# A change to a kernel

A Trainium2 kernel in raw Bass. Each change is traced through the code before it is run; then its result is given, and at the end why.

## The inputs

From the reference program:

~~~python
kernel_name = 'mk_adj_resnorm_d2_adj_r2_a21315'
_drawn_inputs = setup_inputs
def setup_inputs(seed: int=0):
    np.random.seed(seed)
    _w = jnp.asarray
    def _rec_inputs():
        import jax
        import jax.numpy as jnp
        _gk = jax.random.key(seed)
        x = -0.000929 + 1 * jax.random.normal(jax.random.fold_in(_gk, 1), (4096, 128), jnp.float32)
        _a = jax.random.bernoulli(jax.random.fold_in(_gk, 2), 0.000976562, (4096, 4096))
        _af = _a.astype(jnp.float32)
        adj = _af
        return (x, adj)
    x, adj = _rec_inputs()
    def _L0_gnn_setup():
        import jax, jax.numpy as jnp
        import numpy as np
        N, D = (4096, 128)
        EDGE_PROB = 0.005
        COS_EPS = 1e-08
        key = jax.random.key(seed)
        kx, ka = jax.random.split(key)
        x = jax.random.normal(kx, (N, D), dtype=jnp.float32)
        adj = (jax.random.uniform(ka, (N, N)) < EDGE_PROB).astype(jnp.float32)
        return {'t': jnp.float32(0.0), 'x': x, 'adj': adj, 'alpha': jnp.float32(0.5), 'beta': jnp.float32(1.0)}
    _L0_gnn_all = _L0_gnn_setup()
    _L0_gnn_in = {k: v for k, v in _L0_gnn_all.items() if k in ('t', 'alpha', 'beta')}
    del _L0_gnn_all
    def _L1_gnn_setup():
        import jax, jax.numpy as jnp
        import numpy as np
        N = 8192
        IN_DIM = 128
        OUT_DIM = 128
        key = jax.random.key(seed)
        k1, k2, k3 = jax.random.split(key, 3)
        X = jax.random.normal(k1, (N, IN_DIM), dtype=jnp.float32)
        adjm = jax.random.uniform(k2, (N, N), dtype=jnp.float32)
        stdv = float(np.sqrt(2.0 / (IN_DIM + OUT_DIM)))
        weights = jax.random.uniform(k3, (IN_DIM, OUT_DIM), dtype=jnp.float32, minval=-stdv, maxval=stdv)
        return {'X': X, 'adjm': adjm, 'weights': weights}
    _L1_gnn_all = _L1_gnn_setup()
    _L1_gnn_in = {k: v for k, v in _L1_gnn_all.items() if k in ('weights',)}
    del _L1_gnn_all
    return {'x': x, 'adj': adj, 'L0_gnn_t': _L0_gnn_in['t'], 'L0_gnn_alpha': _L0_gnn_in['alpha'], 'L0_gnn_beta': _L0_gnn_in['beta'], 'L1_gnn_weights': _L1_gnn_in['weights']}
def setup_inputs(seed=0):
    import zlib
    import numpy as np
    out = dict(_drawn_inputs(seed))
    spreads = {}
    factors = {}
    for name, (base, spread) in spreads.items():
        noise = np.random.default_rng([zlib.crc32(name.encode()), seed]).standard_normal(out[name].shape)
        drawn = base * np.exp(spread * noise) if base else spread * noise
        out[name] = jnp.asarray(drawn.astype(out[name].dtype))
    for name, factor in factors.items():
        out[name] = (out[name] * factor).astype(out[name].dtype)
    return out
~~~

## The kernel

This version passes the check below. Parts that the changes do not touch are left out, as marked.

~~~python
from contextlib import ExitStack
import concourse.bass as bass
from concourse import mybir
ALU = mybir.AluOpType
ACT = mybir.ActivationFunctionType
AX = mybir.AxisListType
F32 = mybir.dt.float32
F16 = mybir.dt.float16
F8 = mybir.dt.float8e4
U8 = mybir.dt.uint8
U32 = mybir.dt.uint32
I32 = mybir.dt.int32
P = 128
K = 4
BANK = 512
BYTE_ONE = 64
BYTE_F8 = 2.0
XN_SCALE = 64.0
E_SCALE = 4096.0
X_SCALE = 4096.0
W_SCALE = 128.0
LN_EPS = 1e-5
MIN_NORM = 1e-8
LOWEST = -3.0e38
def two_layer_gnn(nc, x, adj, alpha, beta, weights, out):
    N, D = x.shape
    R = N // P
    B = R // K
    CH = 1024
    C = N // CH
    TC = CH // P
    H = N // BANK
    TH = BANK // P
    LAG = 3
    TB = 4
    EXP_ORDER = (2, 3, 0, 1)
    ATTEND_ORDER = (0, 4, 1, 5, 2, 6, 3, 7)
    X_ORDER = (0, 2, 1, 3)
    G = 4
    assert D == P and C == 4 and H == 8 and R == 32 and B == 8
    with ExitStack() as ctx:
        def sb(name, shape, dt):
            return ctx.enter_context(nc.sbuf_tensor(name, shape, dt))
        def psum(name, shape, dt):
            return ctx.enter_context(nc.psum_tensor(name, shape, dt))
        def sem(name):
            return ctx.enter_context(nc.semaphore(name))
        packT = sb("packT", [P, R, CH // K], U32)
        stage = sb("stage", [P, G, N // K], U32)
# ... lines 50 to 52 left out
        x_parts = sb("x_parts", [P, R, 2 * D], F16)
# ... lines 54 to 56 left out
        scores = sb("scores", [P, 2, N], F32)
        u = sb("u", [P, R, D], F32)
        eT_parts = sb("eT_parts", [P, TB, 2, BANK], F16)
        e_parts = sb("e_parts", [P, 2, 2, CH], F16)
        eTx = sb("eTx", [P, 2, 2, 2 * TC, P], F16)
        ident = sb("ident", [P, P], F32)
        col = sb("col", [P, 30], F32)
        packed = sb("packed", [P, 2, CH // K], U32)
        norm = sb("norm", [P, R], F32)
# ... lines 66 to 73 left out
        def c(n):
            return col[:, n:n + 1]
        alpha_c, beta_c, e_alpha, sigma, u_scale, abs_beta = (c(n) for n in range(6))
        neg_max = [c(6), c(29)]
        total, r_total, gain = (c(n) for n in range(7, 10))
# ... lines 79 to 87 left out
        ps_e = psum("ps_e", [P, 4, BANK], F32)
        ps_acc = psum("ps_acc", [P, BANK], F32)
        ps_at = psum("ps_at", [P, BANK], F32)
        x_loaded = [sem(f"x_loaded{q}") for q in range(C)]
# ... lines 92 to 107 left out
        sign_done = sem("sign_done")
# ... lines 109 to 120 left out
        u_init = sem("u_init")
        cast_done = sem("cast_done")
        pack_step = sem("pack_step")
        packed_done = sem("packed_done")
        adj_turned = sem("adj_turned")
# ... lines 126 to 130 left out
        e_turned = sem("e_turned")
        e_hi = sem("e_hi")
        e_lo = sem("e_lo")
        ex_hi = sem("ex_hi")
        ex_lo = sem("ex_lo")
        ex_turned = [sem(f"ex_turned{n}") for n in range(2)]
        attn_part = sem("attn_part")
        u_half = sem("u_half")
        attn_read = sem("attn_read")
        total_done = sem("total_done")
        deg_done = sem("deg_done")
        deg_root = sem("deg_root")
        dis_done = sem("dis_done")
# ... lines 144 to 176 left out
        attn_ps = [ps_acc[:, :], ps_e[:, 3, :]]
# ... lines 178 to 182 left out
        words = [adj_bytes[:, q, :].bitcast(U32).rearrange("p (i w) -> p i w", i=C) for q in range(2)]
        packed_f = [packed[:, q, :].bitcast(F32) for q in range(2)]
        stage8 = [stage[:, n, :].bitcast(F8).rearrange("p (b i k) -> p b i k", b=B, k=K) for n in range(G)]
        def score_bank(h, start):
            return ps_e[:, h - 2 if h < 4 else h - 4, :] if start and h % 4 >= 2 else ps_s[:, h % 2, :]
        block = ctx.enter_context(nc.Block())
        @block.sync
        def _(sp):
            sp.dma_start(x_b[:, 0:2, :], x_v[:, 0:2, :]).then_inc(x_loaded[0], 16)
            sp.dma_start(alpha_c, alpha.rearrange("(a o) -> a o", o=1).to_broadcast([P, 1])).then_inc(small_loaded, 16)
            sp.dma_start(beta_c, beta.rearrange("(a o) -> a o", o=1).to_broadcast([P, 1])).then_inc(small_loaded, 16)
            for q in range(1, C):
                sp.dma_start(x_b[:, 2 * q:2 * q + 2, :], x_v[:, 2 * q:2 * q + 2, :]).then_inc(x_loaded[q], 16)
            sp.dma_start(wts_early, weights).then_inc(w_loaded, 16)
            def land_piece(b, k, i):
                sp.dma_start(land[:, i, :], adj_v[b, k, :, i * CH:(i + 1) * CH]).then_inc(land_full[i], 16)
            def turn_ex(r, q, n):
                sp.wait_ge(ex_lo, 2 * r + (n + 1))
                sp.dma_start_transpose(eTx[:, q, n, :, :],
                                       e_parts[:, n, :, :].rearrange("p a j -> p (a j)")).wait_op(
                                           x_loaded[0], 16, "sem-ge").then_inc(ex_turned[n], 16)
            for i in range(C):
                land_piece(0, 0, i)
            for k in range(1, K):
                for i in range(C):
                    sp.wait_ge(cast_done, (k - 1) * C + i + 1)
                    land_piece(0, k, i)
                    if k == K - 1 and i == 1:
                        turn_ex(0, 0, 1)
                if k == K - 2:
                    turn_ex(0, 0, 0)
                if k == K - 1:
                    turn_ex(1, 1, 0)
            with sp.Fori(1, B) as b:
                for k in range(K):
                    r, q = b * K + (k - 3), (k + 1) % 2
                    for i in range(C):
                        sp.wait_ge(cast_done, b * (K * C) + ((k - 1) * C + i + 1))
                        land_piece(b, k, i)
                        if i == 1:
                            turn_ex(r, q, 1)
                    turn_ex(r + 1, 1 - q, 0)
            for r in (R - 3, R - 2, R - 1):
                turn_ex(r, r % 2, 1)
                if r < R - 1:
                    turn_ex(r + 1, (r + 1) % 2, 0)
            sp.wait_ge(e_turned, R * TB)
            sp.wait_ge(ex_lo, 2 * R)
            sp.dma_start(wts, weights).then_inc(w_loaded, 16)
            with sp.Fori(0, B - 1) as b:
                sp.wait_ge(out_done, b * K + K)
                sp.dma_start(out_v[b], u_b[:, b, :]).then_inc(out_stored, 16)
            for part, r in ((slice(0, 3 * D), R - 1), (slice(3 * D, 4 * D), R)):
                sp.wait_ge(out_done, r)
                sp.dma_start(out_v[B - 1, :, part], u_b[:, B - 1, part]).then_inc(out_stored, 16)
            sp.wait_ge(out_stored, 16 * (B + 1))
        @block.gpsimd
        def _(pool):
# ... lines 241 to 245 left out
            def unit_rows(q):
                pool.wait_ge(rnorm_done, q + 1)
                nc.gpsimd.tensor_tensor(
                    early[:, q * CH:(q + 1) * CH].rearrange("p (r d) -> p r d", d=D), x_keep[:, q * TC:(q + 1) * TC, :],
                    norm_r[:, q * TC:(q + 1) * TC].unsqueeze(2).to_broadcast([P, TC, D]),
                    ALU.mult).then_inc(xn_done[q], 1)
            def sign_block(r, q, first=False):
                if not first:
                    pool.wait_ge(s_done, r * H - H)
                nc.gpsimd.tensor_tensor(xn_signed[:, q, :, :], xn_parts[:, :, bass.ds(r * P, P)],
                                        sign_beta.unsqueeze(2).to_broadcast([P, 2, P]), ALU.mult).then_inc(signed, 1)
            def pack(r, q, first=False):
                pool.wait_ge(cast_done, r * C + C)
                if not first:
                    pool.wait_ge(adj_turned, r - 1)
                nc.gpsimd.tensor_tensor(packed[:, q, :], words[q][:, 0, :], words[q][:, 1, :],
                                        ALU.add).then_inc(pack_step, 1)
                pool.wait_ge(pack_step, 2 * r + 1)
                nc.gpsimd.tensor_tensor(packed[:, q, :], packed[:, q, :], words[q][:, 2, :],
                                        ALU.add).then_inc(pack_step, 1)
                pool.wait_ge(pack_step, 2 * r + 2)
                nc.gpsimd.tensor_tensor(packed[:, q, :], packed[:, q, :], words[q][:, 3, :],
                                        ALU.add).then_inc(packed_done, 1)
            def ex_high(r, q, n, first=False):
                pool.wait_ge(exp_done, r * C + (n + 1))
                if not first:
                    pool.wait_ge(ex_turned[n], r * 16)
                nc.gpsimd.tensor_scalar(e_parts[:, n, 0, :], scores[:, q, (n + 2) * CH:(n + 3) * CH], E_SCALE, 1.0,
                                        ALU.mult, ALU.mult).wait_op(sign_done, 1, "sem-ge").then_inc(ex_hi, 1)
            unit_rows(1)
            unit_rows(3)
            pool.wait_ge(sign_done, 1)
            pool.wait_ge(xnt_lo, 1)
            sign_block(0, 0, first=True)
            sign_block(1, 1, first=True)
            pool.wait_ge(scales_done, 1)
            for n, q in enumerate(X_ORDER):
                x_q, u_q = x_keep[:, q * TC:(q + 1) * TC, :], u[:, q * TC:(q + 1) * TC, :]
                x_both = x_parts[:, q * TC:(q + 1) * TC, :]
                nc.gpsimd.tensor_scalar(u_q, x_q, x_up, 1.0, ALU.mult, ALU.mult).then_inc(x_scaled, 1)
                nc.gpsimd.tensor_scalar(x_both[:, :, 0:D], x_q, x_up, 1.0, ALU.mult, ALU.mult).then_inc(x_hi, 1)
                pool.wait_ge(x_scaled, n + 1)
                pool.wait_ge(x_hi, n + 1)
                nc.gpsimd.tensor_tensor(x_both[:, :, D:2 * D], u_q, x_both[:, :, 0:D], ALU.subtract).then_inc(x_lo, 1)
                if n == 0:
                    pack(0, 0, first=True)
                    ex_high(0, 0, 0, first=True)
                    ex_high(0, 0, 1, first=True)
                if n == 2:
                    sign_block(2, 0)
            pack(1, 1, first=True)
            ex_high(1, 1, 0)
            ex_high(1, 1, 1)
            pool.wait_ge(sigma_done, 1)
            for n, q in enumerate(X_ORDER):
                pool.wait_ge(x_lo, n + 1)
                v = u[:, q * TC:(q + 1) * TC, :].rearrange("p r d -> p (r d)")
                nc.gpsimd.tensor_scalar(v, v, u_scale, 1.0, ALU.mult, ALU.mult).then_inc(u_init, 1)
            sign_block(3, 1)
            pack(2, 0)
            ex_high(2, 0, 0)
            ex_high(2, 0, 1)
            with pool.Fori(2, R - 3, 2) as r:
                sign_block(r + 2, 0)
                pack(r + 1, 1)
                ex_high(r + 1, 1, 0)
                ex_high(r + 1, 1, 1)
                sign_block(r + 3, 1)
                pack(r + 2, 0)
                ex_high(r + 2, 0, 0)
                ex_high(r + 2, 0, 1)
            pack(R - 1, 1)
            pool.wait_ge(dis_done, 1)
            for q in range(C):
                y_q = x_keep[:, q * TC:(q + 1) * TC, :]
                nc.gpsimd.tensor_tensor(y_q, y_q, norm_r[:, q * TC:(q + 1) * TC].unsqueeze(2).to_broadcast([P, TC, D]),
                                        ALU.mult).then_inc(y_done, 1)
                pool.wait_ge(y_done, q + 1)
                nc.gpsimd.tensor_scalar(y_parts[:, q * TC:(q + 1) * TC, 0, :], y_q, 1.0, 1.0,
                                        ALU.mult, ALU.mult).then_inc(y_hi, 1)
                if q < 2:
                    ex_high(R - 1, 1, q)
        @block.scalar
        def _(act):
            def squares(q):
                act.wait_ge(x_loaded[q], 16)
                nc.scalar.activation(early[:, q * CH:(q + 1) * CH],
                                     x_keep[:, q * TC:(q + 1) * TC, :].rearrange("p r d -> p (r d)"),
                                     ACT.Square).then_inc(squares_done, 1)
            def block_squares(q):
                act.wait_ge(x_loaded[q], 16)
                for r in range(q * TC, (q + 1) * TC):
                    ins = nc.scalar.activation(early[:, r * P:(r + 1) * P], x_keep[:, r, :], ACT.Square,
# ... lines 339 to 344 left out
            def cast(r, q, i, first=False):
                if not first:
                    act.wait_ge(packed_done, r - 1)
                act.wait_ge(land_full[i], r * 16 + 16)
                nc.scalar.activation(adj_bytes[:, q, i * CH:(i + 1) * CH], land[:, i, :], ACT.Copy,
                                     scale=float(BYTE_ONE >> i), accum_out=deg[:, i, bass.ds(r, 1)]).then_inc(cast_done, 1)
# ... lines 351 to 368 left out
            nc.scalar.activation(e_alpha, alpha_c, ACT.Exp, scale=-1.0).then_inc(alpha_exp, 1)
            act.wait_ge(scales_done, 1)
            cast(1, 1, 1, first=True)
            def exps(r, q, i):
                if i == EXP_ORDER[0]:
                    act.wait_ge(max_done, r + 1)
                piece = scores[:, q, i * CH:(i + 1) * CH]
                nc.scalar.activation(piece, piece, ACT.Exp, bias=neg_max[q], scale=abs_beta,
                                     accum_out=csum[:, q, i:i + 1]).then_inc(exp_done, 1)
            def e_high(r, b, start=False):
                act.wait_ge(e_turned, r * TB + (b + 1))
                if not start:
                    act.wait_ge(attn_part, r * H + (ATTEND_ORDER.index(b) + 1 - H))
                nc.scalar.activation(eT_parts[:, b, 0, :], ps_e[:, b % 2, :], ACT.Copy,
                                     scale=E_SCALE).then_inc(e_hi, 1)
            def row(r, q, start=False):
                for h in range(H):
                    if h % 2 == 0:
                        e_high(r, h // 2, start)
                    if h < C:
                        cast(r + 2, q, h)
                    else:
                        exps(r + 1, 1 - q, EXP_ORDER[h - C])
            exps(0, 0, 2)
            cast(1, 1, 2, first=True)
            exps(0, 0, 3)
            exps(0, 0, 0)
            cast(1, 1, 3, first=True)
            exps(0, 0, 1)
            row(0, 0, start=True)
            row(1, 1)
            with act.Fori(2, R - 3, 2) as r:
                row(r, 0)
                row(r + 1, 1)
            e_high(R - 2, 0)
            act.wait_ge(deg_done, 1)
            nc.scalar.activation(dis[:, :], dis[:, :], ACT.Sqrt).then_inc(deg_root, 1)
            e_high(R - 2, 1)
            nc.scalar.activation(table_loads[1], eps_c, ACT.Exp)
            for h in range(C, H):
                if h % 2 == 0:
                    e_high(R - 2, h // 2)
                exps(R - 1, 1, EXP_ORDER[h - C])
            for b in range(TB):
                e_high(R - 1, b)
                if b == 0:
                    nc.scalar.activation(table_loads[2], eps_c, ACT.Sqrt)
            def root(r, q, base):
                act.wait_ge(var_done, r + (base + 1))
                nc.scalar.activation(std[:, q:q + 1], var[q], ACT.Sqrt, bias=eps_c).then_inc(std_done, 1)
            def turned_out(r, n):
                act.wait_ge(x1_done, r + 1)
                nc.scalar.activation(u[:, r, :], x1_now[:, n, :], ACT.Copy).then_inc(x1_kept, 1)
                act.wait_ge(x1_turned, r + 1)
                nc.scalar.activation(x1t[:, n % 2, :], ps_s[:, n % 2, 0:P], ACT.Copy).then_inc(x1t_done, 1)
            def xw_high(r, n):
                act.wait_ge(xw_done, r + 1)
# ... lines 426 to 442 left out
            def sum_high(r, n):
                act.wait_ge(rows_done, r + (R + 1))
                nc.scalar.activation(summed[:, n % 2, :], ps_e[:, n, 0:D], ACT.Copy, scale=w_down).then_inc(hi_scaled, 1)
# ... lines 446 to 455 left out
        def _(dve):
# ... lines 457 to 478 left out
            def unit_rows(q):
                dve.wait_ge(rnorm_done, q + 1)
                nc.vector.tensor_tensor(
                    early[:, q * CH:(q + 1) * CH].rearrange("p (r d) -> p r d", d=D), x_keep[:, q * TC:(q + 1) * TC, :],
                    norm_r[:, q * TC:(q + 1) * TC].unsqueeze(2).to_broadcast([P, TC, D]),
                    ALU.mult).then_inc(xn_done[q], 1)
# ... lines 485 to 519 left out
            def store_adj(r):
                dve.wait_ge(adj_turned, r + 1)
                nc.vector.tensor_copy(packT[:, r, :], ps_at[:, 0:CH // K].bitcast(U32)).then_inc(adj_stored, 1)
            def mask(r, q, h, start=False):
                dve.wait_ge(s_done, r * H + (h + 1))
                if not start and h < TB:
                    dve.wait_ge(e_turned, r * TB + (h + 1 - 2 * TB))
                if not start and h >= TB:
                    dve.wait_ge(ex_lo, 2 * r + (h // 2 - 1 - 4))
                dve.wait_ge(cast_done, r * C + (h // 2 + 1))
                o = h * BANK
                nc.vector.tensor_tensor_reduce(
                    scores[:, q, o:o + BANK].rearrange("p (k q) -> p k q", k=K),
                    score_bank(h, r == 0 if start else False).rearrange("p (k q) -> p k q", k=K),
                    adj_bytes[:, q, o:o + BANK].rearrange("p (q k) -> p k q", k=K),
                    1.0 / (XN_SCALE * XN_SCALE * (BYTE_ONE >> (h // 2))), LOWEST, ALU.mult, ALU.max, cmax[:, q, h:h + 1]
                ).wait_op(sign_done, 1, "sem-ge").then_inc(scores_done, 1)
            def row_max(r, q):
                dve.wait_ge(scores_done, r * H + H)
                nc.vector.tensor_reduce(top, cmax[:, q, :], AX.X, ALU.max, negate=True).then_inc(top_done, 1)
                dve.wait_ge(top_done, r + 1)
                nc.vector.tensor_scalar(neg_max[q], top, abs_beta, None, ALU.mult).then_inc(max_done, 1)
            def e_low(r, b):
                dve.wait_ge(e_hi, r * TB + (b + 1))
                nc.vector.scalar_tensor_tensor(eT_parts[:, b, 1, :], ps_e[:, b % 2, :], E_SCALE,
                                               eT_parts[:, b, 0, :], ALU.mult, ALU.subtract).then_inc(e_lo, 1)
            def ex_low(r, q, n):
                dve.wait_ge(ex_hi, 2 * r + (n + 1))
                nc.vector.scalar_tensor_tensor(e_parts[:, n, 1, :], scores[:, q, (n + 2) * CH:(n + 3) * CH], E_SCALE,
                                               e_parts[:, n, 0, :], ALU.mult, ALU.subtract).then_inc(ex_lo, 1)
            def attn_add(r, q):
                dve.wait_ge(attn_part, r * H + H)
                dve.wait_ge(total_done, 3 * r + 3)
                nc.vector.scalar_tensor_tensor(u[:, r, :], attn_ps[q][:, 0:D], gain, u[:, r, :],
                                               ALU.mult, ALU.add).then_inc(u_half, 1)
                dve.wait_ge(u_half, r + 1)
                nc.vector.scalar_tensor_tensor(u[:, r, :], attn_ps[q][:, D:2 * D], gain, u[:, r, :],
                                               ALU.mult, ALU.add).then_inc(attn_read, 1)
            def total_step(r, q, n, start=False):
                if n == 0:
                    dve.wait_ge(exp_done, r * C + C)
                    ins = nc.vector.tensor_reduce(total, csum[:, q, :], AX.X, ALU.add)
                elif n == 1:
                    dve.wait_ge(total_done, 3 * r + 1)
                    ins = nc.vector.reciprocal(r_total, total)
                else:
                    dve.wait_ge(total_done, 3 * r + 2)
                    if not start:
                        dve.wait_ge(attn_read, r)
                    ins = nc.vector.tensor_scalar(gain, r_total, attn_scale, None, ALU.mult)
                ins.then_inc(total_done, 1)
# ... lines 571 to 586 left out
            def stage_block(r, n, pieces=range(C)):
                for i in pieces:
                    nc.vector.tensor_scalar(stage[:, n, i * CH // K:(i + 1) * CH // K], packT[:, r, :], i,
                                            BYTE_ONE * 0x01010101, ALU.logical_shift_left,
                                            ALU.bitwise_and).then_inc(staged, 1)
            def degrees(n):
                if n < C - 1:
                    link(nc.vector.scalar_tensor_tensor(dis[:, :], deg[:, n + 1, :], float(2 << n),
                                                        dis[:, :] if n else deg[:, 0, :], ALU.mult, ALU.add))
                if n == C - 2:
                    nc.vector.tensor_scalar(dis[:, :], dis[:, :], 1.0 / BYTE_ONE, 1.0,
                                            ALU.mult, ALU.max).then_inc(deg_done, 1)
                if n == C - 1:
                    dve.wait_ge(deg_root, 1)
                    link(nc.vector.reciprocal(dis[:, :], dis[:, :]))
                    nc.vector.tensor_scalar(norm_r[:, :], dis[:, :], x_up, None, ALU.mult).then_inc(dis_done, 1)
                    nc.vector.tensor_scalar(dis_out[:, :], dis[:, :], dif_scale, None, ALU.mult).then_inc(dis_done, 1)
            def y_low(q):
                dve.wait_ge(y_hi, q + 1)
                nc.vector.tensor_tensor(y_parts[:, q * TC:(q + 1) * TC, 1, :], x_keep[:, q * TC:(q + 1) * TC, :],
                                        y_parts[:, q * TC:(q + 1) * TC, 0, :], ALU.subtract).then_inc(y_lo, 1)
            def row(r, q, start=False, second=False, last_two=False):
                for h in range(H):
                    if last_two and h == 0:
                        degrees(0)
                        degrees(1)
                        degrees(2)
                    if last_two and h == 2:
                        degrees(3)
                    if h < C:
                        mask(r + 1, 1 - q, h + C, start)
                    elif not last_two:
                        mask(r + 2, q, h - C)
                    if last_two and h in (4, 5):
                        stage_block(0, 0, ((0, 1), (2, 3))[h % 2])
                    if h % 2 == 0:
                        e_low(r, h // 2)
                    if h == 1:
                        ex_low(r, q, 1)
                    if h == 3:
                        row_max(r + 1, 1 - q)
                    if h == 5 and not start:
                        if second:
                            dve.wait_ge(u_init, C)
                        attn_add(r - 1, 1 - q)
                    if h == 6:
                        store_adj(r)
                    if last_two and h == 6:
                        y_low(0)
                    if h == 7:
                        ex_low(r + 1, 1 - q, 0)
                    if last_two and h == 7:
                        stage_block(1, 1, (0, 1))
                    if h in (3, 4, 6):
                        total_step(r, q, (3, 4, 6).index(h), start)
            row(0, 0, start=True)
            row(1, 1, second=True)
            with dve.Fori(2, R - 3, 2) as r:
                row(r, 0)
                row(r + 1, 1)
            dve.wait_ge(cast_done, C * R)
            row(R - 2, 0, last_two=True)
            dve.wait_ge(adj_stored, R - 1)
            for h in range(H):
                if h % 2 == 0:
                    e_low(R - 1, h // 2)
                if h == 1:
                    ex_low(R - 1, 1, 1)
                if h in (0, 2, 4):
                    y_low(h // 2 + 1)
                if h == 0:
                    stage_block(1, 1, (2, 3))
                if h == 5:
                    attn_add(R - 2, 0)
                    store_adj(R - 1)
                    stage_block(2, 2)
                if h in (3, 4, 6):
                    total_step(R - 1, 1, (3, 4, 6).index(h))
            stage_block(3, 3)
            attn_add(R - 1, 1)
            dve.wait_ge(dis_done, 2)
            dve.wait_ge(adj_stored, R)
            def spread(r, q, base):
                dve.wait_ge(relu_done if base else sums_read, r + 1)
                nc.vector.bn_stats(stats[:, :], u[:, r, :]).wait_op(sign_done, 1, "sem-ge").then_inc(bn_done, 1)
                dve.wait_ge(bn_done, r + (base + 1))
                nc.vector.bn_aggr(mv[:, q, :], stats[:, :]).wait_op(sign_done, 1, "sem-ge").then_inc(var_done, 1)
            def head0(r, n, first=False):
                ps = sum_ps[n] if first else ps_e[:, n, :]
                nc.vector.scalar_tensor_tensor(u[:, r, :], ps[:, 0:D], dis_out[:, bass.ds(r, 1)], u[:, r, :],
# ... lines 677 to 739 left out
        def _(pe):
            pe.wait_ge(ident_done, 1)
            def keep_busy(n):
                for _ in range(n):
                    nc.tensor.matmul(ps_acc[:, 0:P], ident[:, :], ident[:, :], start=True, stop=True)
# ... lines 745 to 763 left out
            def turn_adj(r, q, first=False):
                if first:
                    pe.wait_ge(scales_done, 1)
                else:
                    pe.wait_ge(adj_stored, r)
                pe.wait_ge(packed_done, r + 1)
                for n in range(CH // K // P):
                    ins = nc.tensor.transpose(ps_at[:, n * P:(n + 1) * P], packed_f[q][:, n * P:(n + 1) * P],
                                              ident[:, :])
                ins.then_inc(adj_turned, 1)
            def cosines(r, q, h, start=False):
# ... lines 775 to 783 left out
                for part, other in ((0, 0), (0, 1), (1, 0)):
                    ins = nc.tensor.matmul(score_bank(h, start), xn_signed[:, q, part, :], xn_parts[:, other, o:o + BANK],
                                           start=(part == 0 and other == 0), stop=(part == 1))
                ins.then_inc(s_done, 1)
            def turn_e(r, q, b, start=False):
                if b % 2 == 0:
                    pe.wait_ge(exp_done, r * C + (EXP_ORDER.index(b // 2) + 1))
                if not (start and b < 2):
                    pe.wait_ge(e_lo, r * TB + (b - 1))
                for n in range(TH):
                    t = TH * b + n
                    ins = nc.tensor.transpose(ps_e[:, b % 2, n * P:(n + 1) * P], scores[:, q, t * P:(t + 1) * P],
                                              ident[:, :])
                ins.then_inc(e_turned, 1)
            def attend(r, q, k, start=False, early=False):
                b = ATTEND_ORDER[k]
                if b < TB:
                    pe.wait_ge(e_lo, r * TB + (b + 1))
                else:
                    pe.wait_ge(ex_turned[b // 2 - 2], r * 16 + 16)
                if k == 0 and not early:
                    pe.wait_ge(attn_read, r - 1)
                if start:
                    pe.wait_ge(x_lo, X_ORDER.index(b // 2) + 1)
                for n in range(TH):
                    t = TH * b + n
                    if b < TB:
                        hi, lo = (eT_parts[:, b, a, n * P:(n + 1) * P] for a in range(2))
                    else:
                        hi, lo = (eTx[:, q, b // 2 - 2, a * TC + t % TC, :] for a in range(2))
                    nc.tensor.matmul(attn_ps[q][:, 0:2 * D], hi, x_parts[:, t, :],
                                     start=(k == 0 and n == 0), stop=(k == H - 1 and n == TH - 1),
                                     skip_group_check=True)
                    ins = nc.tensor.matmul(attn_ps[q][:, 0:D], lo, x_parts[:, t, 0:D],
                                           start=False, stop=(k == H - 1 and n == TH - 1), skip_group_check=True)
                ins.then_inc(attn_part, 1)
            y_tiles = [y_parts[:, t, :, :] for t in range(R)]
            xw_tiles = [x_parts[:, t, :] for t in range(R)]
            def sums(r, i):
# ... lines 823 to 829 left out
                if i == C - 1:
                    ins.then_inc(rows_done, 1)
            def row(r, q, start=False, left=2, second=False):
                for h in range(H):
                    if h % 2 == 0:
                        turn_e(r, q, h // 2, start)
                    if h == 1:
                        turn_adj(r, q, start)
                    if h < C and left >= 1:
                        cosines(r + 1, 1 - q, h + C)
                    elif h >= C and left >= 2:
                        cosines(r + 2, q, h - C)
                    if h >= LAG:
                        attend(r, q, h - LAG, start, start or second)
                    elif not start:
                        attend(r - 1, 1 - q, h + H - LAG, second)
                    if left == 0 and h >= 1:
                        sums((h - 1) % 2, (h - 1) // 2)
# ... lines 848 to 920 left out
_INS = ["x", "adj", "L0_gnn_alpha", "L0_gnn_beta", "L1_gnn_weights"]
def kernel(**inputs):
# ... lines 923 to 928 left out
    for name in _INS:
        a = _np.ascontiguousarray(inputs[name])
        arrays[f"in_{name}"] = a
        args.append(nc.dram_tensor(f"in_{name}", a.shape, _mybir.dt.from_np(a.dtype), kind="ExternalInput").ap())
    res = nc.dram_tensor("out_0", (4096, 128), _mybir.dt.float32, kind="ExternalOutput").ap()
# ... lines 934 to 937 left out
~~~

## The check

Each version is built for the chip and then run in the instruction-level simulator with its race detector on. The run must end, and the outputs must be finite and agree with the reference within bounds. A version can fail by a data race, a semaphore race, a deadlock, NaN or inf, wrong values, a read of memory that it has not written, or a refusal by the build. The simulator fills memory that was never written with NaN and refuses most reads of bytes that still belong to an earlier tile. The race detector takes semaphore waits and drains, with what follows from them, as order. Queue order serves between TensorE's matmuls and transposes, except in the row-tile case below; on another engine it does not order a compute instruction's write after an earlier compute instruction's read, whatever the distance. It also counts as data races, when nothing orders them, two engines on one PSUM bank and 32-partition quadrant, reads included; two matmuls from different row tiles of one tiling mode into one bank and quadrant; and two Pool instructions in which different Q7 cores both read or both write the same 16 partitions, the cores being counted from each operand's start partition. A wait on an engine's compute instruction covers its earlier compute instructions. Most reads of SBUF or PSUM bytes last written under another tensor's name are refused, padding included.

## Change 1, to the kernel above

~~~diff
--- before.py
+++ after.py
@@ -32,10 +32,14 @@
     H = N // BANK
     TH = BANK // P
     LAG = 3
-    TB = 4
-    EXP_ORDER = (2, 3, 0, 1)
-    ATTEND_ORDER = (0, 4, 1, 5, 2, 6, 3, 7)
-    X_ORDER = (0, 2, 1, 3)
+    TB = 3
+    EXP_ORDER = (2, 3, 1, 0)
+    TURN_ORDER = (2, 0, 1)
+    ATTEND_ORDER = (2, 4, 5, 0, 6, 1, 7, 3)
+    X_ORDER = (1, 2, 0, 3)
+    DMA_BANKS = ((4, 5), (6, 7), (3,))
+    DMA_PIECE = {4: 0, 5: 0, 6: 1, 7: 1, 3: 2}
+    X = len(DMA_BANKS)
     G = 4
     assert D == P and C == 4 and H == 8 and R == 32 and B == 8
     with ExitStack() as ctx:
@@ -57,8 +61,9 @@
         scores = sb("scores", [P, 2, N], F32)
         u = sb("u", [P, R, D], F32)
         eT_parts = sb("eT_parts", [P, TB, 2, BANK], F16)
-        e_parts = sb("e_parts", [P, 2, 2, CH], F16)
+        e_parts = sb("e_parts", [P, 5, 2, BANK], F16)
         eTx = sb("eTx", [P, 2, 2, 2 * TC, P], F16)
+        attn_sb = sb("attn_sb", [P, 2 * D], F32)
         ident = sb("ident", [P, P], F32)
         col = sb("col", [P, 30], F32)
         packed = sb("packed", [P, 2, CH // K], U32)
@@ -133,10 +138,11 @@
         e_lo = sem("e_lo")
         ex_hi = sem("ex_hi")
         ex_lo = sem("ex_lo")
-        ex_turned = [sem(f"ex_turned{n}") for n in range(2)]
+        ex_turned = [sem(f"ex_turned{n}") for n in range(X)]
         attn_part = sem("attn_part")
-        u_half = sem("u_half")
         attn_read = sem("attn_read")
+        attn_half = sem("attn_half")
+        attn_added = sem("attn_added")
         total_done = sem("total_done")
         deg_done = sem("deg_done")
         deg_root = sem("deg_root")
@@ -183,6 +189,14 @@
         words = [adj_bytes[:, q, :].bitcast(U32).rearrange("p (i w) -> p i w", i=C) for q in range(2)]
         packed_f = [packed[:, q, :].bitcast(F32) for q in range(2)]
         stage8 = [stage[:, n, :].bitcast(F8).rearrange("p (b i k) -> p b i k", b=B, k=K) for n in range(G)]
+        ex_tiles = [[eTx[:, q, 0, :, :], eTx[:, q, 1, :, :],
+                     stage[:, G - 1, q * (BANK // 1):(q + 1) * (BANK // 1)].bitcast(F16).rearrange(
+                         "p (t i) -> p t i", i=P)] for q in range(2)]
+        ex_parts = [e_parts[:, 0:2, :, :].rearrange("p n a j -> p (n a j)").rearrange("p (a j) -> p a j", a=2),
+                    e_parts[:, 2:4, :, :].rearrange("p n a j -> p (n a j)").rearrange("p (a j) -> p a j", a=2),
+                    e_parts[:, 4, :, :]]
+        def ex_from(q, n):
+            return scores[:, q, DMA_BANKS[n][0] * BANK:(DMA_BANKS[n][-1] + 1) * BANK]
         def score_bank(h, start):
             return ps_e[:, h - 2 if h < 4 else h - 4, :] if start and h % 4 >= 2 else ps_s[:, h % 2, :]
         block = ctx.enter_context(nc.Block())
@@ -197,18 +211,17 @@
             def land_piece(b, k, i):
                 sp.dma_start(land[:, i, :], adj_v[b, k, :, i * CH:(i + 1) * CH]).then_inc(land_full[i], 16)
             def turn_ex(r, q, n):
-                sp.wait_ge(ex_lo, 2 * r + (n + 1))
-                sp.dma_start_transpose(eTx[:, q, n, :, :],
-                                       e_parts[:, n, :, :].rearrange("p a j -> p (a j)")).wait_op(
-                                           x_loaded[0], 16, "sem-ge").then_inc(ex_turned[n], 16)
+                sp.wait_ge(ex_lo, X * r + (n + 1))
+                sp.dma_start_transpose(ex_tiles[q][n], ex_parts[n].rearrange("p a j -> p (a j)")).wait_op(
+                    x_loaded[0], 16, "sem-ge").then_inc(ex_turned[n], 16)
             for i in range(C):
                 land_piece(0, 0, i)
             for k in range(1, K):
                 for i in range(C):
                     sp.wait_ge(cast_done, (k - 1) * C + i + 1)
                     land_piece(0, k, i)
-                    if k == K - 1 and i == 1:
-                        turn_ex(0, 0, 1)
+                    if k == K - 1 and i in (1, 2):
+                        turn_ex(0, 0, i)
                 if k == K - 2:
                     turn_ex(0, 0, 0)
                 if k == K - 1:
@@ -219,15 +232,16 @@
                     for i in range(C):
                         sp.wait_ge(cast_done, b * (K * C) + ((k - 1) * C + i + 1))
                         land_piece(b, k, i)
-                        if i == 1:
-                            turn_ex(r, q, 1)
+                        if i in (1, 2):
+                            turn_ex(r, q, i)
                     turn_ex(r + 1, 1 - q, 0)
             for r in (R - 3, R - 2, R - 1):
                 turn_ex(r, r % 2, 1)
+                turn_ex(r, r % 2, 2)
                 if r < R - 1:
                     turn_ex(r + 1, (r + 1) % 2, 0)
             sp.wait_ge(e_turned, R * TB)
-            sp.wait_ge(ex_lo, 2 * R)
+            sp.wait_ge(ex_lo, X * R)
             sp.dma_start(wts, weights).then_inc(w_loaded, 16)
             with sp.Fori(0, B - 1) as b:
                 sp.wait_ge(out_done, b * K + K)
@@ -270,8 +284,15 @@
                 pool.wait_ge(exp_done, r * C + (n + 1))
                 if not first:
                     pool.wait_ge(ex_turned[n], r * 16)
-                nc.gpsimd.tensor_scalar(e_parts[:, n, 0, :], scores[:, q, (n + 2) * CH:(n + 3) * CH], E_SCALE, 1.0,
+                nc.gpsimd.tensor_scalar(ex_parts[n][:, 0, :], ex_from(q, n), E_SCALE, 1.0,
                                         ALU.mult, ALU.mult).wait_op(sign_done, 1, "sem-ge").then_inc(ex_hi, 1)
+            def attn_add(r):
+                pool.wait_ge(attn_read, r + 1)
+                nc.gpsimd.tensor_tensor(u[:, bass.ds(r, 1), :], u[:, bass.ds(r, 1), :], attn_sb[:, 0:D].unsqueeze(1),
+                                        ALU.add).wait_op(sign_done, 1, "sem-ge").then_inc(attn_half, 1)
+                pool.wait_ge(attn_half, r + 1)
+                nc.gpsimd.tensor_tensor(u[:, bass.ds(r, 1), :], u[:, bass.ds(r, 1), :], attn_sb[:, D:2 * D].unsqueeze(1),
+                                        ALU.add).wait_op(sign_done, 1, "sem-ge").then_inc(attn_added, 1)
             unit_rows(1)
             unit_rows(3)
             pool.wait_ge(sign_done, 1)
@@ -291,29 +312,40 @@
                     pack(0, 0, first=True)
                     ex_high(0, 0, 0, first=True)
                     ex_high(0, 0, 1, first=True)
+                    ex_high(0, 0, 2, first=True)
                 if n == 2:
                     sign_block(2, 0)
             pack(1, 1, first=True)
             ex_high(1, 1, 0)
             ex_high(1, 1, 1)
+            ex_high(1, 1, 2)
             pool.wait_ge(sigma_done, 1)
             for n, q in enumerate(X_ORDER):
                 pool.wait_ge(x_lo, n + 1)
                 v = u[:, q * TC:(q + 1) * TC, :].rearrange("p r d -> p (r d)")
                 nc.gpsimd.tensor_scalar(v, v, u_scale, 1.0, ALU.mult, ALU.mult).then_inc(u_init, 1)
+            pool.wait_ge(u_init, C)
             sign_block(3, 1)
             pack(2, 0)
+            attn_add(0)
             ex_high(2, 0, 0)
             ex_high(2, 0, 1)
+            ex_high(2, 0, 2)
             with pool.Fori(2, R - 3, 2) as r:
                 sign_block(r + 2, 0)
                 pack(r + 1, 1)
+                attn_add(r - 1)
                 ex_high(r + 1, 1, 0)
                 ex_high(r + 1, 1, 1)
+                ex_high(r + 1, 1, 2)
                 sign_block(r + 3, 1)
                 pack(r + 2, 0)
+                attn_add(r)
                 ex_high(r + 2, 0, 0)
                 ex_high(r + 2, 0, 1)
+                ex_high(r + 2, 0, 2)
+            pack(R - 1, 1)
+            attn_add(R - 3)
             pack(R - 1, 1)
             pool.wait_ge(dis_done, 1)
             for q in range(C):
@@ -323,8 +355,10 @@
                 pool.wait_ge(y_done, q + 1)
                 nc.gpsimd.tensor_scalar(y_parts[:, q * TC:(q + 1) * TC, 0, :], y_q, 1.0, 1.0,
                                         ALU.mult, ALU.mult).then_inc(y_hi, 1)
-                if q < 2:
+                if q < X:
                     ex_high(R - 1, 1, q)
+            attn_add(R - 2)
+            attn_add(R - 1)
         @block.scalar
         def _(act):
             def squares(q):
@@ -375,28 +409,37 @@
                 piece = scores[:, q, i * CH:(i + 1) * CH]
                 nc.scalar.activation(piece, piece, ACT.Exp, bias=neg_max[q], scale=abs_beta,
                                      accum_out=csum[:, q, i:i + 1]).then_inc(exp_done, 1)
-            def e_high(r, b, start=False):
-                act.wait_ge(e_turned, r * TB + (b + 1))
+            def e_high(r, n, start=False):
+                act.wait_ge(e_turned, r * TB + (n + 1))
                 if not start:
-                    act.wait_ge(attn_part, r * H + (ATTEND_ORDER.index(b) + 1 - H))
-                nc.scalar.activation(eT_parts[:, b, 0, :], ps_e[:, b % 2, :], ACT.Copy,
+                    act.wait_ge(attn_part, r * H + (ATTEND_ORDER.index(TURN_ORDER[n]) + 1 - H))
+                nc.scalar.activation(eT_parts[:, n, 0, :], ps_e[:, n, :], ACT.Copy,
                                      scale=E_SCALE).then_inc(e_hi, 1)
-            def row(r, q, start=False):
+            def attn_out(r, q, first=False):
+                act.wait_ge(attn_part, r * H + H)
+                act.wait_ge(total_done, 3 * r + 3)
+                if not first:
+                    act.wait_ge(attn_added, r)
+                nc.scalar.activation(attn_sb[:, :], attn_ps[q][:, 0:2 * D], ACT.Copy,
+                                     scale=gain).then_inc(attn_read, 1)
+            def row(r, q, start=False, second=False):
                 for h in range(H):
-                    if h % 2 == 0:
+                    if h in (0, 2, 4):
                         e_high(r, h // 2, start)
                     if h < C:
                         cast(r + 2, q, h)
                     else:
                         exps(r + 1, 1 - q, EXP_ORDER[h - C])
+                    if h == C - 1 and not start:
+                        attn_out(r - 1, 1 - q, second)
             exps(0, 0, 2)
             cast(1, 1, 2, first=True)
             exps(0, 0, 3)
+            exps(0, 0, 1)
+            cast(1, 1, 3, first=True)
             exps(0, 0, 0)
-            cast(1, 1, 3, first=True)
-            exps(0, 0, 1)
             row(0, 0, start=True)
-            row(1, 1)
+            row(1, 1, second=True)
             with act.Fori(2, R - 3, 2) as r:
                 row(r, 0)
                 row(r + 1, 1)
@@ -405,14 +448,17 @@
             nc.scalar.activation(dis[:, :], dis[:, :], ACT.Sqrt).then_inc(deg_root, 1)
             e_high(R - 2, 1)
             nc.scalar.activation(table_loads[1], eps_c, ACT.Exp)
+            attn_out(R - 3, 1)
             for h in range(C, H):
-                if h % 2 == 0:
-                    e_high(R - 2, h // 2)
+                if h == C:
+                    e_high(R - 2, 2)
                 exps(R - 1, 1, EXP_ORDER[h - C])
             for b in range(TB):
                 e_high(R - 1, b)
                 if b == 0:
                     nc.scalar.activation(table_loads[2], eps_c, ACT.Sqrt)
+            attn_out(R - 2, 0)
+            attn_out(R - 1, 1)
             def root(r, q, base):
                 act.wait_ge(var_done, r + (base + 1))
                 nc.scalar.activation(std[:, q:q + 1], var[q], ACT.Sqrt, bias=eps_c).then_inc(std_done, 1)
@@ -522,10 +568,10 @@
                 nc.vector.tensor_copy(packT[:, r, :], ps_at[:, 0:CH // K].bitcast(U32)).then_inc(adj_stored, 1)
             def mask(r, q, h, start=False):
                 dve.wait_ge(s_done, r * H + (h + 1))
-                if not start and h < TB:
-                    dve.wait_ge(e_turned, r * TB + (h + 1 - 2 * TB))
-                if not start and h >= TB:
-                    dve.wait_ge(ex_lo, 2 * r + (h // 2 - 1 - 4))
+                if not start and h in TURN_ORDER:
+                    dve.wait_ge(e_turned, r * TB + (TURN_ORDER.index(h) + 1 - 2 * TB))
+                if not start and h in DMA_PIECE:
+                    dve.wait_ge(ex_lo, r * X + (DMA_PIECE[h] + 1 - 2 * X))
                 dve.wait_ge(cast_done, r * C + (h // 2 + 1))
                 o = h * BANK
                 nc.vector.tensor_tensor_reduce(
@@ -539,22 +585,14 @@
                 nc.vector.tensor_reduce(top, cmax[:, q, :], AX.X, ALU.max, negate=True).then_inc(top_done, 1)
                 dve.wait_ge(top_done, r + 1)
                 nc.vector.tensor_scalar(neg_max[q], top, abs_beta, None, ALU.mult).then_inc(max_done, 1)
-            def e_low(r, b):
-                dve.wait_ge(e_hi, r * TB + (b + 1))
-                nc.vector.scalar_tensor_tensor(eT_parts[:, b, 1, :], ps_e[:, b % 2, :], E_SCALE,
-                                               eT_parts[:, b, 0, :], ALU.mult, ALU.subtract).then_inc(e_lo, 1)
+            def e_low(r, n):
+                dve.wait_ge(e_hi, r * TB + (n + 1))
+                nc.vector.scalar_tensor_tensor(eT_parts[:, n, 1, :], ps_e[:, n, :], E_SCALE,
+                                               eT_parts[:, n, 0, :], ALU.mult, ALU.subtract).then_inc(e_lo, 1)
             def ex_low(r, q, n):
-                dve.wait_ge(ex_hi, 2 * r + (n + 1))
-                nc.vector.scalar_tensor_tensor(e_parts[:, n, 1, :], scores[:, q, (n + 2) * CH:(n + 3) * CH], E_SCALE,
-                                               e_parts[:, n, 0, :], ALU.mult, ALU.subtract).then_inc(ex_lo, 1)
-            def attn_add(r, q):
-                dve.wait_ge(attn_part, r * H + H)
-                dve.wait_ge(total_done, 3 * r + 3)
-                nc.vector.scalar_tensor_tensor(u[:, r, :], attn_ps[q][:, 0:D], gain, u[:, r, :],
-                                               ALU.mult, ALU.add).then_inc(u_half, 1)
-                dve.wait_ge(u_half, r + 1)
-                nc.vector.scalar_tensor_tensor(u[:, r, :], attn_ps[q][:, D:2 * D], gain, u[:, r, :],
-                                               ALU.mult, ALU.add).then_inc(attn_read, 1)
+                dve.wait_ge(ex_hi, X * r + (n + 1))
+                nc.vector.scalar_tensor_tensor(ex_parts[n][:, 1, :], ex_from(q, n), E_SCALE,
+                                               ex_parts[n][:, 0, :], ALU.mult, ALU.subtract).then_inc(ex_lo, 1)
             def total_step(r, q, n, start=False):
                 if n == 0:
                     dve.wait_ge(exp_done, r * C + C)
@@ -605,7 +643,7 @@
                 dve.wait_ge(y_hi, q + 1)
                 nc.vector.tensor_tensor(y_parts[:, q * TC:(q + 1) * TC, 1, :], x_keep[:, q * TC:(q + 1) * TC, :],
                                         y_parts[:, q * TC:(q + 1) * TC, 0, :], ALU.subtract).then_inc(y_lo, 1)
-            def row(r, q, start=False, second=False, last_two=False):
+            def row(r, q, start=False, last_two=False):
                 for h in range(H):
                     if last_two and h == 0:
                         degrees(0)
@@ -619,16 +657,12 @@
                         mask(r + 2, q, h - C)
                     if last_two and h in (4, 5):
                         stage_block(0, 0, ((0, 1), (2, 3))[h % 2])
-                    if h % 2 == 0:
+                    if h in (0, 2, 4):
                         e_low(r, h // 2)
-                    if h == 1:
-                        ex_low(r, q, 1)
+                    if h in (1, 3):
+                        ex_low(r, q, (h + 1) // 2)
                     if h == 3:
                         row_max(r + 1, 1 - q)
-                    if h == 5 and not start:
-                        if second:
-                            dve.wait_ge(u_init, C)
-                        attn_add(r - 1, 1 - q)
                     if h == 6:
                         store_adj(r)
                     if last_two and h == 6:
@@ -640,7 +674,7 @@
                     if h in (3, 4, 6):
                         total_step(r, q, (3, 4, 6).index(h), start)
             row(0, 0, start=True)
-            row(1, 1, second=True)
+            row(1, 1)
             with dve.Fori(2, R - 3, 2) as r:
                 row(r, 0)
                 row(r + 1, 1)
@@ -648,22 +682,21 @@
             row(R - 2, 0, last_two=True)
             dve.wait_ge(adj_stored, R - 1)
             for h in range(H):
-                if h % 2 == 0:
+                if h in (0, 2, 4):
                     e_low(R - 1, h // 2)
-                if h == 1:
-                    ex_low(R - 1, 1, 1)
+                if h in (1, 3):
+                    ex_low(R - 1, 1, (h + 1) // 2)
                 if h in (0, 2, 4):
                     y_low(h // 2 + 1)
                 if h == 0:
                     stage_block(1, 1, (2, 3))
                 if h == 5:
-                    attn_add(R - 2, 0)
                     store_adj(R - 1)
                     stage_block(2, 2)
                 if h in (3, 4, 6):
                     total_step(R - 1, 1, (3, 4, 6).index(h))
+            dve.wait_ge(attn_added, R)
             stage_block(3, 3)
-            attn_add(R - 1, 1)
             dve.wait_ge(dis_done, 2)
             dve.wait_ge(adj_stored, R)
             def spread(r, q, base):
@@ -785,37 +818,38 @@
                     ins = nc.tensor.matmul(score_bank(h, start), xn_signed[:, q, part, :], xn_parts[:, other, o:o + BANK],
                                            start=(part == 0 and other == 0), stop=(part == 1))
                 ins.then_inc(s_done, 1)
-            def turn_e(r, q, b, start=False):
-                if b % 2 == 0:
+            def turn_e(r, q, n, start=False):
+                b = TURN_ORDER[n]
+                if n < 2:
                     pe.wait_ge(exp_done, r * C + (EXP_ORDER.index(b // 2) + 1))
-                if not (start and b < 2):
-                    pe.wait_ge(e_lo, r * TB + (b - 1))
-                for n in range(TH):
-                    t = TH * b + n
-                    ins = nc.tensor.transpose(ps_e[:, b % 2, n * P:(n + 1) * P], scores[:, q, t * P:(t + 1) * P],
+                if not start:
+                    pe.wait_ge(e_lo, r * TB + (n + 1 - TB))
+                for i in range(TH):
+                    t = TH * b + i
+                    ins = nc.tensor.transpose(ps_e[:, n, i * P:(i + 1) * P], scores[:, q, t * P:(t + 1) * P],
                                               ident[:, :])
                 ins.then_inc(e_turned, 1)
             def attend(r, q, k, start=False, early=False):
                 b = ATTEND_ORDER[k]
-                if b < TB:
-                    pe.wait_ge(e_lo, r * TB + (b + 1))
+                if b in TURN_ORDER:
+                    pe.wait_ge(e_lo, r * TB + (TURN_ORDER.index(b) + 1))
+                    hi, lo = (eT_parts[:, TURN_ORDER.index(b), a, :].rearrange("p (t i) -> p t i", i=P) for a in range(2))
                 else:
-                    pe.wait_ge(ex_turned[b // 2 - 2], r * 16 + 16)
+                    n = DMA_PIECE[b]
+                    pe.wait_ge(ex_turned[n], r * 16 + 16)
+                    width = TH * len(DMA_BANKS[n])
+                    hi, lo = (ex_tiles[q][n][:, a * width + TH * DMA_BANKS[n].index(b):, :] for a in range(2))
                 if k == 0 and not early:
                     pe.wait_ge(attn_read, r - 1)
                 if start:
                     pe.wait_ge(x_lo, X_ORDER.index(b // 2) + 1)
-                for n in range(TH):
-                    t = TH * b + n
-                    if b < TB:
-                        hi, lo = (eT_parts[:, b, a, n * P:(n + 1) * P] for a in range(2))
-                    else:
-                        hi, lo = (eTx[:, q, b // 2 - 2, a * TC + t % TC, :] for a in range(2))
-                    nc.tensor.matmul(attn_ps[q][:, 0:2 * D], hi, x_parts[:, t, :],
-                                     start=(k == 0 and n == 0), stop=(k == H - 1 and n == TH - 1),
+                for i in range(TH):
+                    t = TH * b + i
+                    nc.tensor.matmul(attn_ps[q][:, 0:2 * D], hi[:, i, :], x_parts[:, t, :],
+                                     start=(k == 0 and i == 0), stop=(k == H - 1 and i == TH - 1),
                                      skip_group_check=True)
-                    ins = nc.tensor.matmul(attn_ps[q][:, 0:D], lo, x_parts[:, t, 0:D],
-                                           start=False, stop=(k == H - 1 and n == TH - 1), skip_group_check=True)
+                    ins = nc.tensor.matmul(attn_ps[q][:, 0:D], lo[:, i, :], x_parts[:, t, 0:D],
+                                           start=False, stop=(k == H - 1 and i == TH - 1), skip_group_check=True)
                 ins.then_inc(attn_part, 1)
             y_tiles = [y_parts[:, t, :, :] for t in range(R)]
             xw_tiles = [x_parts[:, t, :] for t in range(R)]
@@ -831,7 +865,7 @@
                     ins.then_inc(rows_done, 1)
             def row(r, q, start=False, left=2, second=False):
                 for h in range(H):
-                    if h % 2 == 0:
+                    if h in (0, 2, 4):
                         turn_e(r, q, h // 2, start)
                     if h == 1:
                         turn_adj(r, q, start)
~~~

### Trace

1. Hunks in order.
 - Constants: TB 4→3, new `EXP_ORDER`, `TURN_ORDER`, `ATTEND_ORDER`, `X_ORDER`, `DMA_BANKS`, `DMA_PIECE`, X=3.
 - Buffers: `e_parts` becomes [P,5,2,512]; `attn_sb` [P,256] F32 is new.
 - Semaphores: `ex_turned` has three; `u_half` goes; `attn_half` and `attn_added` come.
 - Views: `ex_tiles` puts the third transposed piece in `stage` slot 3; `ex_parts` and `ex_from` are new.
 - Sync: `turn_ex` counts X per row, and n=2 is added.
 - Pool: `ex_high` gains a third piece; `attn_add` moves here; the tail gets `pack(R - 1, 1)` and `attn_add(R - 3)` in front of the existing `pack(R - 1, 1)`.
 - ScalarE: `e_high` uses ps_e banks 0 to 2; `attn_out` evacuates `attn_ps` into `attn_sb`.
 - VectorE: `mask`, `e_low` and `ex_low` are reindexed; its `attn_add` is removed; `dve.wait_ge(attn_added, R)` precedes `stage_block(3, 3)`.
 - TensorE: `turn_e` and `attend` are reindexed.

2. Shapes. `ex_parts[0]` is 2·2·512 = 2048 elements, viewed as [2,1024]; `DMA_BANKS[0]` covers 1024 scores, so they agree. Piece 2 is [2,512]. The third `ex_tiles` view takes 512 U32, or 1024 F16, which is 8 tiles of 128; q=1 ends at word 1024 = N//K. In `attend`, width is 8 for the pairs and 4 for bank 3, so `a*width + 4*index` selects the right half. These indices hold. SBUF growth per partition is 2 KiB for `e_parts` (8→10 KiB) plus 1 KiB for `attn_sb`, less 4 KiB for `eT_parts` (8→6 is 2 KiB).

3. Correction to step 2: `eT_parts` goes from 4·2·512·2 = 8 KiB to 6 KiB, a saving of 2 KiB, so the net growth is 1 KiB. That is small.

4. Do the exponent waits match the order? `EXP_ORDER` (2,3,1,0): `ex_high(r,q,2)` waits `exp_done` 4r+3, which covers chunk 1 with bank 3. `turn_e` n=0 (bank 2) waits 4r+3, n=1 (bank 0) waits 4r+4, and n=2 (bank 1) follows on the same queue. Each is covered.

5. Could the `eTx` or `stage` piece of row r+2 land while `attend(r)` reads? `turn_ex(r+2,q,0)` waits `ex_lo` 3(r+2)+1, issued by VectorE in row r+1 at h=7. At h=6 there, `total_step(r+1,…,2)` waits `attn_read` r+1, met only by `attn_out(r)` after `attn_part` 8r+8. TensorE has finished with the row by then. Pieces 1 and 2 come later still. At the end, `stage_block(3, 3)` sits behind `attn_added` 32.

6. Does Pool stall in the steady loop? For r=2: `sign_block(4)`, `pack(3)`, then `attn_add(1)` waits `attn_read` 2. `attn_out(1)` is in ScalarE `row(2)` at h=3, after `cast(4,…,3)`, which needs `packed_done` 3, supplied by the `pack(2)` before the loop. `attn_part` 16 comes from TensorE row 2 at h=2, whose bank-3 attend needs `ex_turned[2]` 32, from `ex_high(1,1,2)` issued earlier. `attn_out(1)` also needs `attn_added` 1, given by `attn_add(0)`. No cycle arises.
 The last trip, r=28, runs `pack(29)`, `attn_add(27)`, `pack(30)`, `attn_add(28)` and `ex_high(30)`. Row adds 0 to 28 are then done, and 29, 30 and 31 are in the tail, in order.

7. `attn_sb` is written by `attn_out(r)` after `attn_added` r, and read after `attn_read` r+1. Pool's second add waits `attn_half` r+1. `u` is preceded by `u_init` C. The Pool operands are all SBUF, and ScalarE does the PSUM read, so the Trainium skill's ban on GpSimd in PSUM is kept.

8. The tail of Pool now reads:
 `pack(R - 1, 1)` / `attn_add(R - 3)` / `pack(R - 1, 1)`.
 Is the repeat harmless? A pack of row 31 writes `packed[:, 1, :]` three times. Before the tail, `pack_step` has two increments per row for rows 0 to 30, or 62. The first pack of 31 raises it to 63, then 64, and its third instruction raises `packed_done` to 32.

9. Second pack of 31. Its opening waits are `cast_done` 128 and `adj_turned` 30. Its first instruction rewrites `packed[:, 1, :]` with words 0 + words 1. The intervening `attn_add(29)` waits `attn_half` 30, and since a wait on an engine's compute instruction covers its earlier compute instructions, the first pack is complete before this write. That pair closes.

10. Does anything hold the second pack off TensorE's read? `turn_adj(31, 1)` waits `adj_stored` 31 and `packed_done` 32, then transposes `packed_f[1]`. `packed_done` 32 is reached by the first pack. `adj_turned` 30 on Pool covers rows up to 29 only; `attn_read` 30 covers `attend` of row 29, which ends in TensorE row 30 at h=2. `turn_adj(31)` is later, at row 31, h=1. So no wait puts the transposes before the second pack's writes, and none puts those writes before the transposes: TensorE never asks for `packed_done` 33. Pool writes and TensorE reads the same bytes unordered.

11. Inside the second pack the in-place chain also loses its order. `pool.wait_ge(pack_step, 2 * r + 1)` asks for 63, and the next for 64, while the semaphore already stands at 64. Both pass at once, so the second addition reads and rewrites `packed[:, 1, :]` with no wait on the first addition. Queue order on Pool is not taken as order for a read after a write. The Trainium skill adds that completion gates only what waits on an instruction's semaphore. This fault is present on every schedule.

12. Other tail places. `ex_high(31,1,q)` for q<3 follows `dis_done` and the y work; `dis_done` depends on ScalarE's square root in row 30 and VectorE `degrees`, neither waiting for those pieces. `attn_add(30)` and `attn_add(31)` come after them. No hang shows here.

13. Weighing. Indexing, transposed tiles and the moved accumulation hold. The repeated pack leaves unordered accesses to `packed[:, 1, :]`, on Pool itself and against TensorE's transposes of row 31. Stale sums in `packT` row 31 could follow on some schedules, but the lack of order is certain, and nothing found stops the run before it. The forecast is a data race.

Verdict before the run: it fails with a data race (chance of passing: 3 in 100).

### Result

The version failed with a data race.

~~~text
RaceCondition: Single-core race (core 0)
READ(packed) without proper synchronization with prior op WRITE(packed) which is Pool instruction #308, but this READ is only synchronized with Pool instructions through #306.
Prior Instruction I-583 :  PL TensorTensor wait:S[adj_turned]>=30 out=[dt.uint32@packed_set+256:[[512, 128], [1, 256]]] in=[dt.uint32@adj_bytes_set+1024:[[2048, 128], [1, 256]], dt.uint32@adj_bytes_set+1280:[[2048, 128], [1, 256]]] op=AluOpType.add  update:S[pack_step]++1
Current Instruction I-585 :  PL TensorTensor wait:S[pack_step]>=63 out=[dt.uint32@packed_set+256:[[512, 128], [1, 256]]] in=[dt.uint32@packed_set+256:[[512, 128], [1, 256]], dt.uint32@adj_bytes_set+1536:[[2048, 128], [1, 256]]] op=AluOpType.add  update:S[pack_step]++1
~~~

## Trying a fix

Step 11 found it: I-583 (Pool #308, the WRITE) and I-585 (the READ, synchronized only through #306) are the repeated pack's first two additions, and `pack_step` >= 63 is already met. Row 31 needs one pack; keeping the one before `attn_add(R - 3)` matches the loop.

~~~diff
--- before.py
+++ after.py
@@ -347,5 +347,4 @@
             pack(R - 1, 1)
             attn_add(R - 3)
-            pack(R - 1, 1)
             pool.wait_ge(dis_done, 1)
             for q in range(C):
~~~

With one pack of row 31, its waits for 63 and 64 on `pack_step` each need the preceding addition, and `packed_done` 32 releases TensorE after the last write. No count waits for the second pack, and no space is added. `attn_add(29)` still waits only for row 29. The remaining risk lies in the tail that the first fault hid, above all left-out `sums` lines against `stage_block(3, 3)`, now behind `attn_added` 32; that seems the smaller weight. Chance of passing: 85 in 100.

The patched version passed the check.

The run confirms that one pack of row 31 suffices for the check and that the tail ends; it was not run on a chip. The patch cures the fault: the waits for 63 and 64 on `pack_step` are fresh again. No order is added, and no intended part of the change is given up. The forecast's doubt about `sums` concerned left-out lines; this run met no fault there. No other printed tail call is repeated.

## Why change 1 failed

The deciding rule comes from the check and the message: a wait that old increments already meet orders nothing newer, and Pool queue order does not serve. In the kernel before the change one pack of row 31 made 63 and 64 fresh values.

On a chip the reported pair is unclear: all these operands name 128 partitions in the same layout, so each Q7 core rereads its own 16, and the Trainium skill's "GPSIMD Engine Reference" states a stale read only for partitions that another core wrote. The second pack against `turn_adj(31, 1)`, which asks only `packed_done` 32, is also unordered by the printed lines and could give partial sums (not run).

The trace in hindsight. Step 11 decided it, and the recount of `pack_step` in step 8 (62, then 64) holds. Step 2 is false in "less 4 KiB for `eT_parts`", where the saving is 2 KiB; step 3 corrects it to a net growth of 1 KiB. Step 10's conflict with TensorE's transposes is a second, likely fault that the message does not name; it rests partly on the left-out call of `row` for row 31, and the patched version lacks it, since one pack remains. The pass settles, for the check, the indexing, `stage` slot and `attn_sb` doubts of steps 2 and 4 to 7, and that the tail in step 12 does not hang.

To carry over. When an edit moves calls around a loop's tail, check that each call with row-numbered waits runs once per row, or that a repeat waits for counts of its own: otherwise the repeat finds its semaphore counts already met, and its in-place steps lose their order unless another wait or an explicit drain gives it.
